# A change to a kernel

A Trainium2 kernel in Tile. Each change is traced through the code before it is run; then its result is given, and at the end why.

## The inputs

From the reference program:

~~~python
kernel_name = 'mk_macaron_d1_jaxref_r4_38c966'
~~~

The reference program's inputs, by name, type and shape:

~~~text
L0_attn_x: float32 [4, 512, 512]
L0_attn_w_in: float32 [2560, 512]
L0_attn_w_out: float32 [512, 512]
L0_ffn_switch_w: float32 [8, 262144]
L0_ffn_switch_b: float32 [8]
L0_ffn_w1: float32 [8, 32, 32]
L0_ffn_b1: float32 [8, 32]
L0_ffn_w2: float32 [8, 32, 32]
L0_ffn_b2: float32 [8, 32]
L0_ffn_w3: float32 [512, 512]
L0_ffn_b3: float32 [512]
~~~

## The kernel

This version passes the check below.

~~~python
from contextlib import ExitStack
import concourse.bass as bass
import concourse.tile as tile
from concourse import mybir
from concourse.masks import make_identity
from concourse._compat import with_exitstack
F32 = mybir.dt.float32
F32R = mybir.dt.float32r
I32 = mybir.dt.int32
AF = mybir.ActivationFunctionType
ALU = mybir.AluOpType
AX = mybir.AxisListType
P = 128
B, S, D = 4, 512, 512
H = 16
HD = D // H
DR = 16
E = 8
NST = S // P
NKC = D // P
CHUNK = 64
LN_EPS = 1e-5
RMS_EPS = 1.1920928955078125e-07
PMIN = 1e-6
RSQRT_SEED = float(0x5F3759DF)
NSET = 2
@with_exitstack
def kernel_body(
    ctx: ExitStack,
    tc: tile.TileContext,
    x: bass.AP,
    w_in: bass.AP,
    w_out: bass.AP,
    switch_w: bass.AP,
    switch_b: bass.AP,
    w1e: bass.AP,
    w2e: bass.AP,
    b12e: bass.AP,
    w3: bass.AP,
    b3: bass.AP,
    out: bass.AP,
):
    nc = tc.nc
    const = ctx.enter_context(tc.tile_pool(name="const", bufs=1))
    big = ctx.enter_context(tc.tile_pool(name="big", bufs=4))
    wts = ctx.enter_context(tc.tile_pool(name="wts", bufs=14))
    stg = ctx.enter_context(tc.tile_pool(name="stg", bufs=2))
    sp = ctx.enter_context(tc.tile_pool(name="sp", bufs=29))
    small = ctx.enter_context(tc.tile_pool(name="small", bufs=2))
    ps_mm = ctx.enter_context(tc.tile_pool(name="ps_mm", bufs=5, space=bass.MemoryType.PSUM))
    ps_aux = ctx.enter_context(tc.tile_pool(name="ps_aux", bufs=3, space=bass.MemoryType.PSUM))
    def mm_bank(name):
        return ps_mm.tile([P, 512], F32, tag="mm", name=name)
    def aux_bank(name):
        return ps_aux.tile([P, 512], F32, tag="aux", name=name)
    def slot(name, dtype=F32):
        return sp.tile([P, 512], dtype, tag="s", name=name)
    x_t = {}
    NPC = D // (2 * HD)
    def load_sw(stage, st):
        t = big.tile([P, NPC, E * 2 * HD], F32, tag="big", name=f"sw{stage}_{st}")
        for i in range(0, NPC, 2):
            nc.sync.dma_start(t[:, i : i + 2, :], switch_w[st, :, i : i + 2, :])
        return t.rearrange("p i (e d) -> p i e d", e=E)
    def load_x(st):
        for b in range(B):
            t = const.tile([P, D], F32, tag=f"x{st}_{b}", name=f"x{st}_{b}")
            nc.sync.dma_start(t, x[b, st * P : (st + 1) * P, :])
            x_t[b, st] = t
    sw1 = []
    for xs in ((0,), (1, 2), (3,), ()):
        for st in xs:
            load_x(st)
        sw1.append(load_sw(1, len(sw1)))
    swb = const.tile([P, E], F32, tag="swb", name="swb")
    nc.scalar.dma_start(swb, switch_b.partition_broadcast(P))
    hb3 = const.tile([P, D], F32, tag="hb3", name="hb3")
    nc.scalar.dma_start(hb3, b3.partition_broadcast(P))
    w1_t = const.tile([P, HD, E], F32, tag="w1_t", name="w1_t")
    w2_t = const.tile([P, HD, E], F32, tag="w2_t", name="w2_t")
    b12_t = const.tile([P, 2, E], F32, tag="b12_t", name="b12_t")
    for j in range(4):
        r = slice(j * HD, (j + 1) * HD)
        nc.scalar.dma_start(w1_t[r], w1e)
        nc.scalar.dma_start(w2_t[r], w2e)
        nc.scalar.dma_start(b12_t[r], b12e)
    ident = const.tile([P, P], F32, tag="ident", name="ident")
    make_identity(nc, ident)
    ones = const.tile([P, P], F32, tag="ones", name="ones")
    nc.gpsimd.memset(ones, 1.0)
    rms_eps = const.tile([P, 1], F32, tag="rms_eps", name="rms_eps")
    nc.gpsimd.memset(rms_eps, RMS_EPS)
    two = const.tile([P, 1], F32, tag="two", name="two")
    nc.gpsimd.memset(two, 2.0)
    lower = const.tile([P, E, E], F32, tag="lower", name="lower")
    nc.gpsimd.memset(lower, 1.0)
    nc.gpsimd.affine_select(
        out=lower,
        in_=lower,
        pattern=[[1, E], [-1, E]],
        compare_op=ALU.is_gt,
        fill=0.0,
        base=0,
        channel_multiplier=0,
    )
    diag = const.tile([P, DR], F32, tag="diag", name="diag")
    nc.vector.tensor_reduce(
        diag, ident.rearrange("p (j d i) -> p d j i", d=DR, i=2), AX.XY, ALU.add
    )
    head = const.tile([P, 4], F32, tag="head", name="head")
    nc.vector.tensor_reduce(head, ident.rearrange("p (j d) -> p j d", d=HD), AX.X, ALU.add)
    pair = const.tile([P, 2], F32, tag="pair", name="pair")
    nc.vector.tensor_add(pair, head[:, 0:2], head[:, 2:4])
    batch = {n: const.tile([P, n], F32, tag=f"batch{n}", name=f"batch{n}") for n in (2, 4)}
    rows = ident.rearrange("p (a d i) -> p a i d", a=2, i=2)
    for a in range(2):
        nc.vector.tensor_reduce(batch[4][:, 2 * a : 2 * a + 2], rows[:, a], AX.X, ALU.add)
    nc.vector.tensor_add(batch[2], batch[4][:, 0:2], batch[4][:, 2:4])
    hm = const.tile([P, 4, 8], F32, tag="hm", name="hm")
    nc.vector.tensor_scalar(
        hm, head.unsqueeze(2).to_broadcast([P, 4, 8]), 1.0 / HD, None, ALU.mult
    )
    spread = const.tile([P, B, 4, HD], F32R, tag="spread", name="spread")
    for b in range(B):
        nc.vector.tensor_copy(
            spread[:, b],
            ident[:, b * HD : (b + 1) * HD]
            .rearrange("p (j r) -> p j r", r=8)[:, :, 0:1]
            .to_broadcast([P, 4, HD]),
        )
    nc.gpsimd.tensor_scalar(hb3, hb3, 0.5, None, ALU.mult)
    bds = []
    for i in range(NSET):
        hi = const.tile([P, 2, P], F32R, tag=f"bdh{i}", name=f"bdh{i}")
        lo = const.tile([P, 2, P], F32R, tag=f"bdl{i}", name=f"bdl{i}")
        w2d = const.tile([P, 2, HD], F32, tag=f"bd2{i}", name=f"bd2{i}")
        for t in (hi, lo, w2d):
            nc.gpsimd.memset(t.bitcast(F32) if t.dtype == F32R else t, 0.0)
        bds.append((hi, lo, w2d))
    def split(src, hi, lo, lo_engine):
        nc.scalar.copy(hi, src)
        lo_engine.tensor_tensor(lo, src, hi, ALU.subtract)
    def load_split(src, name):
        f = stg.tile([P, 512], F32, tag="stg", name=f"{name}_f")
        nc.sync.dma_start(f, src)
        hi = wts.tile([P, 512], F32R, tag="w", name=f"{name}_h")
        lo = wts.tile([P, 512], F32R, tag="w", name=f"{name}_l")
        split(f, hi, lo, nc.gpsimd)
        return hi, lo
    def mm3(ps, a, b, first, last):
        (ah, al), (bh, bl) = a, b
        nc.tensor.matmul(ps, lhsT=ah, rhs=bh, start=first, stop=False)
        nc.tensor.matmul(ps, lhsT=ah, rhs=bl, start=False, stop=False)
        nc.tensor.matmul(ps, lhsT=al, rhs=bh, start=False, stop=last)
    class Norm:
        def __init__(self, srcs, name):
            self.srcs = srcs
            self.r, self.nb = layer_norm(srcs, name)
        def apply(self, i, out, cols=slice(None)):
            nc.scalar.activation(
                out,
                self.srcs[i][:, cols],
                AF.Identity,
                bias=self.nb[:, i : i + 1],
                scale=self.r[:, i : i + 1],
            )
    def layer_norm(srcs, name):
        mv = small.tile([P, 4, 2], F32, tag="mv", name=f"mv_{name}")
        for i, src in enumerate(srcs):
            stats = small.tile([P, nc.vector.BN_STATS_DIM], F32, tag="stats", name=f"st_{name}_{i}")
            nc.vector.bn_stats(stats, src)
            nc.vector.bn_aggr(mv[:, i, :], stats)
        v = small.tile([P, 4], F32, tag="ln_v", name=f"v_{name}")
        nc.vector.tensor_scalar(v, mv[:, :, 1], LN_EPS, None, ALU.add)
        r = small.tile([P, 4], F32, tag="ln_r", name=f"r_{name}")
        nc.vector.tensor_scalar(
            r.bitcast(I32), v.bitcast(I32), -0.5, RSQRT_SEED, ALU.mult, ALU.add
        )
        t = small.tile([P, 4], F32, tag="ln_t", name=f"t_{name}")
        for _ in range(3):
            nc.vector.tensor_mul(t, r, r)
            nc.vector.scalar_tensor_tensor(t, t, -0.5, v, ALU.mult, ALU.mult)
            nc.vector.scalar_tensor_tensor(r, t, 1.5, r, ALU.add, ALU.mult)
        nb = small.tile([P, 4], F32, tag="ln_n", name=f"n_{name}")
        nc.vector.scalar_tensor_tensor(nb, mv[:, :, 0], -1.0, r, ALU.mult, ALU.mult)
        return r, nb
    class Features:
        def __init__(self, xls, name, keep):
            self.xls, self.name, self.keep = xls, name, keep
            self.X = big.tile([P, 2, NKC, S], F32R, tag="big", name=f"X_{name}")
            self.kept = []
        def chunk(self, kc):
            tp = aux_bank(f"tp_{self.name}_{kc}")
            for st in range(NST):
                nc.tensor.transpose(
                    tp[:, st * P : (st + 1) * P], self.xls(st, kc), ident
                )
            split(tp, self.X[:, 0, kc, :], self.X[:, 1, kc, :], nc.vector)
            if self.keep:
                xf = slot(f"xf_{self.name}_{kc}")
                nc.scalar.copy(xf, tp)
                self.kept.append(xf)
        def part(self, kc):
            return self.X[:, 0, kc, :], self.X[:, 1, kc, :]
    class Router:
        def __init__(self, stage, bs):
            self.stage, self.bs = stage, bs
            self.acc = mm_bank(f"acc{stage}")
        def tokens(self, st, sw):
            pairs = self.bs[::2]
            ng = 4 // len(pairs)
            n = D // DR // ng
            for gg in range(n):
                for q in range(4):
                    g = gg * ng + q % ng
                    half, gh = divmod(g, D // DR // 2)
                    sub = D // DR // NPC
                    nc.tensor.matmul(
                        self.acc[q * HD : (q + 1) * HD, : E * DR],
                        lhsT=xp[pairs[q // ng], st, half][:, gh * HD : (gh + 1) * HD],
                        rhs=sw[:, g // sub, :, g % sub * DR : (g % sub + 1) * DR],
                        start=(st == 0 and gg == 0),
                        stop=(st == NST - 1 and gg == n - 1),
                    )
        def finish(self):
            return select(self.stage, self.bs, self.acc)
    def select(stage, bs, acc):
        nb = len(bs)
        block = batch[nb]
        picked = slot(f"picked{stage}")[:, : E * DR].rearrange("p (e d) -> p e d", d=DR)
        nc.vector.tensor_mul(
            picked,
            acc[:, : E * DR].rearrange("p (e d) -> p e d", d=DR),
            diag.unsqueeze(1).to_broadcast([P, E, DR]),
        )
        part = small.tile([P, E], F32, tag="part", name=f"part{stage}")
        nc.vector.tensor_reduce(part, picked, AX.X, ALU.add)
        partb = small.tile([P, nb, E], F32, tag="partb", name=f"partb{stage}")
        nc.vector.tensor_mul(
            partb,
            part.unsqueeze(1).to_broadcast([P, nb, E]),
            block.unsqueeze(2).to_broadcast([P, nb, E]),
        )
        lg = aux_bank(f"lg{stage}")
        nc.tensor.matmul(
            lg[:, : nb * E],
            lhsT=ones,
            rhs=partb.rearrange("p b e -> p (b e)"),
            start=True,
            stop=True,
        )
        probs = small.tile([P, nb, E], F32, tag="probs", name=f"probs{stage}")
        nc.vector.tensor_add(
            probs,
            lg[:, : nb * E].rearrange("p (b e) -> p b e", e=E),
            swb.unsqueeze(1).to_broadcast([P, nb, E]),
        )
        red = small.tile([P, nb], F32, tag="red", name=f"max{stage}")
        nc.vector.tensor_reduce(red, probs, AX.X, ALU.max)
        nc.vector.tensor_sub(probs, probs, red.unsqueeze(2).to_broadcast([P, nb, E]))
        nc.scalar.activation(probs, probs, AF.Exp)
        rsum = small.tile([P, nb], F32, tag="red", name=f"sum{stage}")
        nc.vector.tensor_reduce(rsum, probs, AX.X, ALU.add)
        nc.vector.reciprocal(rsum, rsum)
        nc.vector.tensor_mul(probs, probs, rsum.unsqueeze(2).to_broadcast([P, nb, E]))
        before = small.tile([P, nb, E, E], F32, tag="before", bufs=1, name=f"before{stage}")
        tied = small.tile([P, nb, E, E], F32, tag="tied", bufs=1, name=f"tied{stage}")
        rank = small.tile([P, nb, E], F32, tag="rank", name=f"rank{stage}")
        other = probs.unsqueeze(2).to_broadcast([P, nb, E, E])
        own = probs.unsqueeze(3).to_broadcast([P, nb, E, E])
        nc.vector.tensor_tensor(tied, other, own, ALU.is_equal)
        nc.vector.tensor_tensor(before, other, own, ALU.is_gt)
        nc.vector.tensor_mul(tied, tied, lower.unsqueeze(1).to_broadcast([P, nb, E, E]))
        nc.vector.tensor_add(before, before, tied)
        nc.vector.tensor_reduce(rank, before, AX.X, ALU.add)
        hot = small.tile([P, 2, nb, E], F32, tag="hot", name=f"hot{stage}")
        for k in range(2):
            nc.vector.tensor_scalar(hot[:, k], rank, float(k), None, ALU.is_equal)
        mix = small.tile([P, nb, 3, E], F32, tag="mix", name=f"mix{stage}")
        nc.vector.tensor_scalar(mix[:, :, 0], hot[:, 1], pair[:, 1:2], None, ALU.mult)
        nc.vector.scalar_tensor_tensor(
            mix[:, :, 0], hot[:, 0], pair[:, 0:1], mix[:, :, 0], ALU.mult, ALU.add
        )
        nc.vector.tensor_mul(mix[:, :, 1], mix[:, :, 0], probs)
        nc.vector.tensor_add(mix[:, :, 2], hot[:, 0], hot[:, 1])
        nc.vector.tensor_mul(mix[:, :, 2], mix[:, :, 2], probs)
        bprod = small.tile([P, nb, 2, E], F32, tag="bprod", name=f"bprod{stage}")
        nc.vector.tensor_mul(
            bprod, mix[:, :, 0::2, :], b12_t.unsqueeze(1).to_broadcast([P, nb, 2, E])
        )
        biases = small.tile([P, nb, 2], F32, tag="biases", name=f"biases{stage}")
        nc.vector.tensor_reduce(biases, bprod, AX.X, ALU.add)
        return {b: (hot[:, :, i], mix[:, i], biases[:, i]) for i, b in enumerate(bs)}
    nset = [0]
    def choose(stage, b, chosen):
        hot, mix, biases = chosen
        hi, lo, w2d = bds[nset[0] % NSET]
        nset[0] += 1
        prod = slot(f"prod{stage}_{b}").rearrange("p (k f e) -> p k f e", k=2, e=E)
        nc.vector.tensor_mul(
            prod,
            w1_t.unsqueeze(1).to_broadcast([P, 2, HD, E]),
            hot.unsqueeze(2).to_broadcast([P, 2, HD, E]),
        )
        sel = small.tile([P, 2 * HD], F32, tag="sel", name=f"sel{stage}_{b}")
        nc.vector.tensor_reduce(sel.rearrange("p (k f) -> p k f", k=2), prod, AX.X, ALU.add)
        prod2 = slot(f"prod2{stage}_{b}")[:, : HD * E].rearrange("p (f e) -> p f e", e=E)
        nc.vector.tensor_mul(
            prod2, w2_t, mix[:, 1].unsqueeze(1).to_broadcast([P, HD, E])
        )
        sel2 = small.tile([P, HD], F32, tag="sel2", name=f"sel2{stage}_{b}")
        nc.vector.tensor_reduce(sel2, prod2, AX.X, ALU.add)
        for j in range(4):
            r = slice(j * HD, (j + 1) * HD)
            cols = slice(j % 2 * 2 * HD, (j % 2 + 1) * 2 * HD)
            split(sel[r], hi[r, j // 2, cols], lo[r, j // 2, cols], nc.vector)
        for j in range(2):
            r = slice(j * 2 * HD, (j + 1) * 2 * HD)
            nc.gpsimd.tensor_copy(w2d[r, j, :], sel2[r])
        return hi, lo, w2d, biases
    def load_w3(stage):
        return [load_split(w3[kc], f"w3{stage}_{kc}") for kc in range(NKC)]
    class Ffn:
        def __init__(self, stage, b, xls, last):
            self.stage, self.b, self.last = stage, b, last
            self.feat = Features(xls, f"f{stage}_{b}", True)
            self.hs = {}
            self.oT = []
        def choose(self, chosen):
            self.hi, self.lo, self.w2d, self.biases = choose(self.stage, self.b, chosen)
        def hidden(self, hc):
            self.hs[hc] = []
            for u in range(2):
                n = f"{self.stage}_{self.b}_{hc}_{u}"
                ph = mm_bank(f"ph{n}")
                mm3(ph, (self.hi[:, u, :], self.lo[:, u, :]), self.feat.part(hc), True, True)
                h = wts.tile([P, 512], F32, tag="w", name=f"h{n}")
                nc.scalar.activation(h, ph, AF.Gelu, bias=self.biases[:, 0:1])
                self.hs[hc].append(h)
        def mixed(self, hc):
            n = f"{self.stage}_{self.b}_{hc}"
            po = mm_bank(f"po{n}")
            for u, h in enumerate(self.hs.pop(hc)):
                nc.tensor.matmul(
                    po[u * 2 * HD : (u + 1) * 2 * HD, :],
                    lhsT=self.w2d.rearrange("p h d -> p (h d)"),
                    rhs=h,
                    start=True,
                    stop=True,
                )
            o = self.feat.kept[hc]
            nc.vector.scalar_tensor_tensor(o, po, self.biases[:, 1:2], o, ALU.add, ALU.add)
            oh = slot(f"oh{n}", F32R)
            ol = slot(f"ol{n}", F32R)
            split(o, oh, ol, nc.vector)
            self.oT.append((oh, ol))
        def project(self, w3s, sts=range(NST)):
            b = self.b
            for st in sts:
                t = slice(st * P, (st + 1) * P)
                py = mm_bank(f"py{self.stage}_{b}_{st}")
                for kc in range(NKC):
                    oh, ol = self.oT[kc]
                    mm3(py, (oh[:, t], ol[:, t]), w3s[kc], kc == 0, kc == NKC - 1)
                xs = x_t[b, st]
                nc.vector.scalar_tensor_tensor(xs, py, 0.5, xs, ALU.mult, ALU.add)
                if self.last:
                    nc.sync.dma_start(out[b, t, :], xs)
    def add_b3(b, st):
        nc.gpsimd.tensor_add(x_t[b, st], x_t[b, st], hb3)
    start_t = const.tile([P, S], F32, tag="start", name="start_t")
    nc.gpsimd.memset(start_t, 0.0)
    def load_wi(c, which):
        return load_split(w_in[c, which], f"wi{c}_{which}")
    def proj(name, w, X):
        wh, wl = (t.rearrange("p (k m) -> p k m", k=NKC) for t in w)
        ps = mm_bank(name)
        for kc in range(NKC):
            mm3(
                ps,
                (wh[:, kc, :], wl[:, kc, :]),
                (X[:, 0, kc, :], X[:, 1, kc, :]),
                kc == 0,
                kc == NKC - 1,
            )
        return ps
    class Chunk:
        def __init__(self, c):
            self.c = c
            self.wq = load_wi(c, 0)
            self.qs, self.ys, self.ta, self.v, self.g = {}, {}, {}, {}, {}
        def q(self, b, X):
            c = self.c
            if b == 0:
                self.ms = aux_bank(f"ms{c}")
            pq = proj(f"pq_{c}_{b}", self.wq, X)
            q = slot(f"q_{c}_{b}")
            nc.scalar.copy(q, pq)
            sq = slot(f"sq_{c}_{b}")
            nc.scalar.activation(sq, pq, AF.Square)
            nc.tensor.matmul(
                self.ms[b * HD : (b + 1) * HD, :],
                lhsT=hm.rearrange("p j r -> p (j r)"),
                rhs=sq,
                start=True,
                stop=True,
            )
            self.qs[b] = q
        def norm(self):
            c = self.c
            rq = slot(f"rq_{c}")
            nc.scalar.activation(rq, self.ms, AF.Sqrt, bias=rms_eps)
            nc.vector.reciprocal(rq, rq)
            self.rh = slot(f"rh_{c}", F32R)
            self.rl = slot(f"rl_{c}", F32R)
            split(rq, self.rh, self.rl, nc.vector)
        def load(self):
            self.w = {i: load_wi(self.c, i) for i in (1, 3, 2, 4)}
            self.wo = load_split(w_out[self.c], f"wo{self.c}")
        def memory(self, b, X):
            self.keys(b, X)
            self.values(b, X)
            self.gates(b, X)
        def keys(self, b, X):
            n = f"{self.c}_{b}"
            pk = proj(f"pk_{n}", self.w[1], X)
            t = slot(f"t_{n}")
            nc.scalar.activation(t, pk, AF.Tanh)
            pa = proj(f"pa_{n}", self.w[3], X)
            a = slot(f"a_{n}")
            nc.scalar.activation(a, pa, AF.Sigmoid, bias=two)
            self.ta[b] = (t, a)
        def values(self, b, X):
            n = f"{self.c}_{b}"
            pv = proj(f"pv_{n}", self.w[2], X)
            v = slot(f"v_{n}")
            nc.scalar.copy(v, pv)
            self.v[b] = v
        def gates(self, b, X):
            n = f"{self.c}_{b}"
            v = self.v[b]
            rb = aux_bank(f"rb_{n}")
            lhsT = spread[:, b].rearrange("p j d -> p (j d)")
            nc.tensor.matmul(rb, lhsT=lhsT, rhs=self.rh, start=True, stop=False)
            nc.tensor.matmul(rb, lhsT=lhsT, rhs=self.rl, start=False, stop=True)
            q = self.qs[b]
            nc.vector.tensor_mul(q, rb, q)
            pg = proj(f"pg_{n}", self.w[4], X)
            gate = slot(f"g_{n}")
            nc.scalar.activation(gate, pg, AF.Sigmoid)
            nc.gpsimd.tensor_mul(q, q, gate)
            nc.scalar.activation(gate, pg, AF.Sigmoid, scale=-1.0)
            nc.gpsimd.tensor_mul(gate, gate, v)
            self.g[b] = gate
        def scan(self, b):
            n = f"{self.c}_{b}"
            t, a = self.ta.pop(b)
            v, q, gate = self.v.pop(b), self.qs.pop(b), self.g.pop(b)
            nc.vector.tensor_scalar(a, a, 0.9995, 0.6, ALU.min, ALU.max)
            nc.vector.tensor_copy(
                start_t.rearrange("p (n c) -> p n c", c=CHUNK)[:, :, 0:1],
                a.rearrange("p (n c) -> p n c", c=CHUNK)[:, :, 0:1],
            )
            prefix = slot(f"prefix_{n}")
            nc.vector.tensor_tensor_scan(prefix, a, start_t, 0.0, ALU.mult, ALU.max)
            nc.vector.scalar_tensor_tensor(t, t, 1.0 / PMIN, v, ALU.mult, ALU.mult)
            nc.vector.scalar_tensor_tensor(t, prefix, PMIN, t, ALU.min, ALU.mult)
            nc.vector.tensor_tensor_scan(t, a, t, 0.0, ALU.mult, ALU.add)
            nc.vector.tensor_mul(t, t, q)
            nc.vector.tensor_add(t, t, gate)
            yh = slot(f"yh_{n}", F32R)
            yl = slot(f"yl_{n}", F32R)
            split(t, yh, yl, nc.vector)
            self.ys[b] = (yh, yl)
        def output(self, b):
            yh, yl = self.ys.pop(b)
            for st in range(NST):
                r = slice(st * P, (st + 1) * P)
                pz = aux_bank(f"pz_{self.c}_{b}_{st}")
                mm3(pz, (yh[:, r], yl[:, r]), self.wo, True, True)
                xs = x_t[b, st]
                nc.vector.tensor_add(xs, pz, xs)
    xp = {}
    fs = {}
    def new_xp(stage, bp, st):
        for half in range(2):
            xp[bp, st, half] = slot(f"xp{stage}_{bp}_{st}_{half}")
    def apply_xp(norm, i, b, st):
        for half in range(2):
            cols = slice(half * (D // 2), (half + 1) * (D // 2))
            norm.apply(i, xp[b // 2 * 2, st, half][:, b % 2 :: 2], cols)
        add_b3(b, st)
    def new_ffn(stage, b):
        tiles = {(st, half): xp[b // 2 * 2, st, half] for st in range(NST) for half in range(2)}
        def cols(st, kc):
            return tiles[st, kc // 2][:, kc % 2 * 2 * P + b % 2 : (kc % 2 + 1) * 2 * P : 2]
        fs[stage, b] = Ffn(stage, b, cols, stage == 2)
    def norm_attention(b):
        norm = Norm([x_t[b, st] for st in range(NST)], f"a_{b}")
        xls = []
        for st in range(NST):
            xl = slot(f"xl_{b}_{st}")
            norm.apply(st, xl)
            xls.append(xl)
        return lambda st, kc: xls[st][:, kc * P : (kc + 1) * P]
    def norm_ffn2(b):
        norm = Norm([x_t[b, st] for st in range(NST)], f"r2_{b}")
        for st in range(NST):
            if b % 2 == 0:
                new_xp(2, b, st)
            apply_xp(norm, st, b, st)
    def features(stage, b):
        new_ffn(stage, b)
        for kc in range(NKC):
            fs[stage, b].feat.chunk(kc)
    r1 = Router("1", list(range(B)))
    for st in range(NST):
        norm = Norm([x_t[b, st] for b in range(B)], f"r1_{st}")
        for b in range(B):
            if b % 2 == 0:
                new_xp(1, b, st)
            apply_xp(norm, b, b, st)
    for st in range(NST):
        r1.tokens(st, sw1[st])
        if st and st < 3:
            features(1, st - 1)
    chosen = r1.finish()
    fs[1, 0].choose(chosen[0])
    features(1, 2)
    w3s = load_w3(1)
    c0 = Chunk(0)
    As = {}
    def ffn_units(stage, before, after):
        n = B * NKC
        for u in range(n + 2):
            b, hc = divmod(u, NKC)
            before(u)
            if u < n:
                fs[stage, b].hidden(hc)
            if u == 0:
                new_ffn(stage, 3)
            if u < NKC:
                fs[stage, 3].feat.chunk(hc)
            if 1 <= u <= n:
                fs[stage, (u - 1) // NKC].mixed((u - 1) % NKC)
            if hc == 1 and b + 1 < B:
                fs[stage, b + 1].choose(chosen[b + 1])
            if hc == 1 and b >= 1:
                fs[stage, b - 1].project(w3s)
            after(u)
    def before(u):
        b, hc = divmod(u - 8, NKC)
        if b >= 0:
            if hc == 0:
                As[b] = Features(axl[b], f"a_{b}", False)
            As[b].chunk(hc)
    axl = {}
    def after(u):
        b, hc = divmod(u - 5, NKC)
        if b >= 0 and hc == 0:
            axl[b] = norm_attention(b)
    ffn_units(1, before, after)
    c0.q(0, As[0].X)
    As[2].chunk(2)
    As[2].chunk(3)
    c0.q(1, As[1].X)
    c0.q(2, As[2].X)
    As[3] = Features(axl[3], "a_3", False)
    for kc in range(NKC):
        As[3].chunk(kc)
    c0.q(3, As[3].X)
    ch = c0
    for c in range(NKC - 1):
        ch.norm()
        ch.load()
        for b in range(B):
            ch.memory(b, As[b].X)
            if b:
                ch.output(b - 1)
            ch.scan(b)
        nxt = Chunk(c + 1)
        for b in range(B):
            nxt.q(b, As[b].X)
            if b == 1:
                ch.output(3)
        ch = nxt
    ch.norm()
    ch.load()
    r20 = Router("20", [0, 1])
    ch.memory(0, As[0].X)
    ch.scan(0)
    sw = [load_sw("20", 0)]
    ch.memory(1, As[1].X)
    sw.append(load_sw("20", 1))
    ch.output(0)
    norm_ffn2(0)
    ch.scan(1)
    ch.memory(2, As[2].X)
    sw.append(load_sw("20", 2))
    ch.output(1)
    norm_ffn2(1)
    ch.scan(2)
    w3s = load_w3(2)
    ch.keys(3, As[3].X)
    ch.values(3, As[3].X)
    for st in range(NST):
        if st == 3:
            sw.append(load_sw("20", 3))
        r20.tokens(st, sw[st])
    chosen = r20.finish()
    ch.gates(3, As[3].X)
    features(2, 0)
    features(2, 1)
    fs[2, 0].choose(chosen[0])
    ch.scan(3)
    ch.output(2)
    sw = [load_sw("22", st) for st in range(NST)]
    norm_ffn2(2)
    def hidden(u):
        fs[2, u // NKC].hidden(u % NKC)
    def mixed(u):
        fs[2, u // NKC].mixed(u % NKC)
    hidden(0)
    for u in range(1, 3):
        hidden(u)
        mixed(u - 1)
    fs[2, 1].choose(chosen[1])
    hidden(3)
    mixed(2)
    ch.output(3)
    norm_ffn2(3)
    for u in range(4, 6):
        hidden(u)
        mixed(u - 1)
    fs[2, 0].project(w3s)
    r22 = Router("22", [2, 3])
    for st in range(NST):
        r22.tokens(st, sw[st])
    chosen = r22.finish()
    for u in range(6, 8):
        hidden(u)
        mixed(u - 1)
    features(2, 2)
    mixed(7)
    fs[2, 2].choose(chosen[2])
    fs[2, 1].project(w3s)
    features(2, 3)
    fs[2, 3].choose(chosen[3])
    hidden(8)
    for u in range(9, B * NKC):
        hidden(u)
        mixed(u - 1)
        if u == 13:
            fs[2, 2].project(w3s)
    mixed(B * NKC - 1)
    fs[2, 3].project(w3s)
def kernel(
    L0_attn_x,
    L0_attn_w_in,
    L0_attn_w_out,
    L0_ffn_switch_w,
    L0_ffn_switch_b,
    L0_ffn_w1,
    L0_ffn_b1,
    L0_ffn_w2,
    L0_ffn_b2,
    L0_ffn_w3,
    L0_ffn_b3,
):
    import numpy as np
    import concourse.bacc as bacc
    from concourse.bass_utils import run_bass_kernel_spmd
    w_in = (
        np.asarray(L0_attn_w_in)
        .reshape(5, NKC, P, NKC, P)
        .transpose(1, 0, 4, 3, 2)
        .reshape(NKC, 5, P, D)
    )
    w_out = np.asarray(L0_attn_w_out).T.reshape(NKC, P, D)
    switch_w = (
        np.asarray(L0_ffn_switch_w)
        .reshape(E, NST, P, D // (2 * HD), 2 * HD)
        .transpose(1, 2, 3, 0, 4)
        .reshape(NST, P, D // (2 * HD), E * 2 * HD)
    )
    w1 = np.asarray(L0_ffn_w1).transpose(2, 1, 0)
    w2 = np.asarray(L0_ffn_w2).transpose(2, 1, 0)
    b12 = np.stack([np.asarray(L0_ffn_b1).T, np.asarray(L0_ffn_b2).T], axis=1)
    w3 = np.asarray(L0_ffn_w3).T.reshape(NKC, P, D)
    nc = bacc.Bacc("TRN2", target_bir_lowering=False, num_devices=1)
    arrays, args = {}, []
    for name, a in (
        ("x", L0_attn_x),
        ("w_in", w_in),
        ("w_out", w_out),
        ("switch_w", switch_w),
        ("switch_b", L0_ffn_switch_b),
        ("w1", w1),
        ("w2", w2),
        ("b12", b12),
        ("w3", w3),
        ("b3", L0_ffn_b3),
    ):
        a = np.ascontiguousarray(a)
        arrays[f"in_{name}"] = a
        args.append(
            nc.dram_tensor(f"in_{name}", a.shape, mybir.dt.from_np(a.dtype), kind="ExternalInput").ap()
        )
    args.append(nc.dram_tensor("out_0", (B, S, D), F32, kind="ExternalOutput").ap())
    with tile.TileContext(nc) as tc:
        kernel_body(tc, *args)
    r = run_bass_kernel_spmd(nc, [arrays], core_ids=[0])
    return r.results[0]["out_0"]
~~~

## The check

Each version is built for the chip and then run in the instruction-level simulator with its race detector on. The run must end, and the outputs must be finite and agree with the reference within bounds. A version can fail by a data race, a semaphore race, a deadlock, NaN or inf, wrong values, a read of memory that it has not written, or a refusal by the build. The simulator fills memory that was never written with NaN and refuses most reads of bytes that still belong to an earlier tile. Tile gives a tile its slot at its first write; tiles of one tag take their slots in the order in which the code first writes them, while other ready work may be reordered; a deadlock over slots is found when the kernel is built. The race detector takes semaphore waits and drains, with what follows from them, as order. Queue order serves between TensorE's matmuls and transposes, except in the row-tile case below; on another engine it does not order a compute instruction's write after an earlier compute instruction's read, whatever the distance. It also counts as data races, when nothing orders them, two engines on one PSUM bank and 32-partition quadrant, reads included; two matmuls from different row tiles of one tiling mode into one bank and quadrant; and two Pool instructions in which different Q7 cores both read or both write the same 16 partitions, the cores being counted from each operand's start partition. A wait on an engine's compute instruction covers its earlier compute instructions. Most reads of SBUF or PSUM bytes last written under another tensor's name are refused, padding included.

## Change 1, to the kernel above

~~~diff
--- before.py
+++ after.py
@@ -139,7 +139,7 @@
         bds.append((hi, lo, w2d))
     def split(src, hi, lo, lo_engine):
         nc.scalar.copy(hi, src)
-        lo_engine.tensor_tensor(lo, src, hi, ALU.subtract)
+        return lo_engine.tensor_tensor(lo, src, hi, ALU.subtract)
     def load_split(src, name):
         f = stg.tile([P, 512], F32, tag="stg", name=f"{name}_f")
         nc.sync.dma_start(f, src)
@@ -155,14 +155,16 @@
     class Norm:
         def __init__(self, srcs, name):
             self.srcs = srcs
-            self.r, self.nb = layer_norm(srcs, name)
+            self.r, self.nb, self.last = layer_norm(srcs, name)
         def apply(self, i, out, cols=slice(None)):
-            nc.scalar.activation(
-                out,
-                self.srcs[i][:, cols],
-                AF.Identity,
-                bias=self.nb[:, i : i + 1],
-                scale=self.r[:, i : i + 1],
+            tc.keep_in_program_order(
+                nc.scalar.activation(
+                    out,
+                    self.srcs[i][:, cols],
+                    AF.Identity,
+                    bias=self.nb[:, i : i + 1],
+                    scale=self.r[:, i : i + 1],
+                )
             )
     def layer_norm(srcs, name):
         mv = small.tile([P, 4, 2], F32, tag="mv", name=f"mv_{name}")
@@ -182,8 +184,8 @@
             nc.vector.scalar_tensor_tensor(t, t, -0.5, v, ALU.mult, ALU.mult)
             nc.vector.scalar_tensor_tensor(r, t, 1.5, r, ALU.add, ALU.mult)
         nb = small.tile([P, 4], F32, tag="ln_n", name=f"n_{name}")
-        nc.vector.scalar_tensor_tensor(nb, mv[:, :, 0], -1.0, r, ALU.mult, ALU.mult)
-        return r, nb
+        last = nc.vector.scalar_tensor_tensor(nb, mv[:, :, 0], -1.0, r, ALU.mult, ALU.mult)
+        return r, nb, last.ins
     class Features:
         def __init__(self, xls, name, keep):
             self.xls, self.name, self.keep = xls, name, keep
@@ -224,6 +226,9 @@
                     )
         def finish(self):
             return select(self.stage, self.bs, self.acc)
+    def load_table(func, src):
+        t = small.tile([P, 1], F32, tag="table", name=f"table_{func.name}")
+        tc.keep_in_program_order(nc.scalar.activation(t, src, func))
     def select(stage, bs, acc):
         nb = len(bs)
         block = batch[nb]
@@ -259,6 +264,8 @@
         nc.vector.tensor_reduce(red, probs, AX.X, ALU.max)
         nc.vector.tensor_sub(probs, probs, red.unsqueeze(2).to_broadcast([P, nb, E]))
         nc.scalar.activation(probs, probs, AF.Exp)
+        if stage == "1":
+            load_table(AF.Gelu, probs[:, 0, 0:1])
         rsum = small.tile([P, nb], F32, tag="red", name=f"sum{stage}")
         nc.vector.tensor_reduce(rsum, probs, AX.X, ALU.add)
         nc.vector.reciprocal(rsum, rsum)
@@ -313,11 +320,11 @@
         for j in range(4):
             r = slice(j * HD, (j + 1) * HD)
             cols = slice(j % 2 * 2 * HD, (j % 2 + 1) * 2 * HD)
-            split(sel[r], hi[r, j // 2, cols], lo[r, j // 2, cols], nc.vector)
+            last = split(sel[r], hi[r, j // 2, cols], lo[r, j // 2, cols], nc.vector)
         for j in range(2):
             r = slice(j * 2 * HD, (j + 1) * 2 * HD)
             nc.gpsimd.tensor_copy(w2d[r, j, :], sel2[r])
-        return hi, lo, w2d, biases
+        return hi, lo, w2d, biases, last.ins
     def load_w3(stage):
         return [load_split(w3[kc], f"w3{stage}_{kc}") for kc in range(NKC)]
     class Ffn:
@@ -327,7 +334,8 @@
             self.hs = {}
             self.oT = []
         def choose(self, chosen):
-            self.hi, self.lo, self.w2d, self.biases = choose(self.stage, self.b, chosen)
+            self.hi, self.lo, self.w2d, self.biases, last = choose(self.stage, self.b, chosen)
+            return last
         def hidden(self, hc):
             self.hs[hc] = []
             for u in range(2):
@@ -352,7 +360,7 @@
             nc.vector.scalar_tensor_tensor(o, po, self.biases[:, 1:2], o, ALU.add, ALU.add)
             oh = slot(f"oh{n}", F32R)
             ol = slot(f"ol{n}", F32R)
-            split(o, oh, ol, nc.vector)
+            split(o, oh, ol, nc.gpsimd)
             self.oT.append((oh, ol))
         def project(self, w3s, sts=range(NST)):
             b = self.b
@@ -509,6 +517,7 @@
             if b % 2 == 0:
                 new_xp(2, b, st)
             apply_xp(norm, st, b, st)
+        return norm.last
     def features(stage, b):
         new_ffn(stage, b)
         for kc in range(NKC):
@@ -520,13 +529,14 @@
             if b % 2 == 0:
                 new_xp(1, b, st)
             apply_xp(norm, b, b, st)
+    load_table(AF.Exp, two)
     for st in range(NST):
         r1.tokens(st, sw1[st])
         if st and st < 3:
             features(1, st - 1)
     chosen = r1.finish()
-    fs[1, 0].choose(chosen[0])
-    features(1, 2)
+    with tc.issue_after(fs[1, 0].choose(chosen[0])):
+        features(1, 2)
     w3s = load_w3(1)
     c0 = Chunk(0)
     As = {}
@@ -557,13 +567,14 @@
     axl = {}
     def after(u):
         b, hc = divmod(u - 5, NKC)
-        if b >= 0 and hc == 0:
+        if 0 <= b < 3 and hc == 0:
             axl[b] = norm_attention(b)
     ffn_units(1, before, after)
-    c0.q(0, As[0].X)
     As[2].chunk(2)
     As[2].chunk(3)
+    c0.q(0, As[0].X)
     c0.q(1, As[1].X)
+    axl[3] = norm_attention(3)
     c0.q(2, As[2].X)
     As[3] = Features(axl[3], "a_3", False)
     for kc in range(NKC):
@@ -598,8 +609,8 @@
     ch.memory(2, As[2].X)
     sw.append(load_sw("20", 2))
     ch.output(1)
-    norm_ffn2(1)
-    ch.scan(2)
+    with tc.issue_after(norm_ffn2(1)):
+        ch.scan(2)
     w3s = load_w3(2)
     ch.keys(3, As[3].X)
     ch.values(3, As[3].X)
@@ -610,28 +621,31 @@
     chosen = r20.finish()
     ch.gates(3, As[3].X)
     features(2, 0)
-    features(2, 1)
     fs[2, 0].choose(chosen[0])
+    ch.output(2)
     ch.scan(3)
-    ch.output(2)
-    sw = [load_sw("22", st) for st in range(NST)]
-    norm_ffn2(2)
+    sw = [load_sw("22", st) for st in range(2)]
     def hidden(u):
         fs[2, u // NKC].hidden(u % NKC)
     def mixed(u):
         fs[2, u // NKC].mixed(u % NKC)
+    new_ffn(2, 1)
     hidden(0)
     for u in range(1, 3):
+        for kc in range(2 * u - 2, 2 * u):
+            fs[2, 1].feat.chunk(kc)
         hidden(u)
         mixed(u - 1)
-    fs[2, 1].choose(chosen[1])
+    ch.output(3)
     hidden(3)
     mixed(2)
-    ch.output(3)
-    norm_ffn2(3)
+    fs[2, 1].choose(chosen[1])
+    norm_ffn2(2)
     for u in range(4, 6):
         hidden(u)
         mixed(u - 1)
+    sw += [load_sw("22", st) for st in range(2, NST)]
+    norm_ffn2(3)
     fs[2, 0].project(w3s)
     r22 = Router("22", [2, 3])
     for st in range(NST):
~~~

### Trace

1. The hunks, in order.
 - `split` returns the subtract instruction.
 - `Norm` keeps `last`; `apply` wraps its ACTIVATE in `tc.keep_in_program_order`; `layer_norm` returns `last.ins`.
 - New `load_table` adds tag "table" ([P,1], pool `small`). It is called with Gelu in `select` for stage "1" and with Exp on `two` after the first norms.
 - `choose` returns its last DVE subtract; `Ffn.choose` passes it on.
 - `mixed` moves `ol` from DVE to Pool.
 - `norm_ffn2` returns `norm.last`.
 - `features(1, 2)` and `ch.scan(2)` go inside `tc.issue_after`.
 - `norm_attention(3)` moves between `c0.q(1)` and `c0.q(2)`; chunks 2 and 3 of `As[2]` move ahead of `c0.q(0)`.
 - Stage 2 reorders `output(2)`, `scan(3)`, the "22" loads, the chunks of `fs[2, 1]`, `output(3)`, `choose(chosen[1])` and the norms of batches 2 and 3. Tags "big", "s", "w", "aux" and "mm" are affected.

2. Python values. `choose` returns five items and `Ffn.choose` unpacks five. `last` is bound by `for j in range(4)`. Every `split` there uses `nc.vector`, so the edge's engine is DVE. `norm_ffn2` defines `norm` before `return norm.last`. `load_table` is defined before `r1.finish()` calls `select`. The names resolve.

3. `load_table`. The output `t` is only written. Its sources are `two`, filled by the memset of 2.0, and `probs[:, 0, 0:1]`, written just before by the Exp ACTIVATE. The later `tensor_mul(probs, ...)` is a write after this read on another engine, and Tile tracks it as an access of `probs`. The operands are [128,1] SBUF on ScalarE. Values are exp(2) and Gelu of a number in (0,1], so finite.

4. Is there room for "table"? Bytes per partition: big 4×16384 = 65536; wts 28672; stg 4096; sp 29×2048 = 59392; const about 47192; small about 5776. The sum is 210664. Rounding small tiles up to 32 bytes adds about 312, and "table" adds 64, giving about 211040. The Trainium skill's page on SBUF gives about 208 KiB usable, 212992 bytes. It fits.

5. `split(o, oh, ol, nc.gpsimd)`. `po` is in PSUM, which Pool cannot touch, but `o` is `self.feat.kept[hc]`, an SBUF slot; `oh` and `ol` are SBUF slots too. `load_split` uses the same F32/F32R form on Pool. Could two Q7 cores meet on one partition group? All three operands start at partition 0 and span 128, so core k keeps partitions 16k to 16k+15. `oh` is written by ACT and read by Pool, a cross-engine dependence that Tile waits on. Closed, against Pool instructions whose operands also start at partition 0.

6. Does `issue_after(choose(1,0))` form a slot cycle? The block's DVE work is the `lo` subtracts of `features(1, 2)`. Their `tp` banks are held until those subtracts run, and those now follow `choose`. `choose` follows `select`, which needs an aux bank for `lg1`. The code writes `lg1` before any `tp_f1_2`, so `lg1` gets its bank first; no later aux tile stands in front of `choose`. `prod` and `prod2` also precede the new `xf` slots. No cycle.

7. `issue_after(norm_ffn2(1))`. The edge goes from the DVE work of `scan(2)` to the last DVE instruction of norm r2_1. That one needs `x_t[1]`, hence `output(1)`, hence `scan(1)`, all earlier. It needs tags `mv` and `ln_*` with two slots: r2_0 and r2_1 sit there together, a_3 being long applied. It needs nothing that `scan(2)` frees.

8. The moved attention norm. `after` now acts at u = 5, 9, 13 only. `axl[3]` is set after `ffn_units`, where `project` of batch 3 ran at u = 17 (b=4, hc=1), so `x_t[3]` is complete. `Features(axl[3], ...)` comes later. `before` reaches u = 17 with `As[2].chunk(1)`, so chunks 2 and 3 are still owed and precede `c0.q(2)`. After u = 17 the FFN holds no "s" slots, so four `xl` and the q tiles fit in 29.

9. "big" in stage 2, four slots. After r20 and `gates(3)` the sw20 tiles and `As[3].X` are free. X_f2_0, sw22_0, sw22_1 and X_f2_1 fill four. sw22_2 is asked for after `hidden(5)` and takes X_f2_0's slot, freed at `hidden(3)`. sw22_3 needs another: `r22.tokens(0, sw[0])` or `hidden(7)` frees one. Do these depend on sw22_3? tokens(0) reads sw22_0 and xp of batches 2 and 3; the norms need no big slot; `hidden(7)` reads X_f2_1. Neither stands behind that DMA. X_f2_2 then follows freed tiles.

10. "s" in stage 2. After `gates(3)`: t, a, v, q, gate of batch 3 (5), xp 8, ys2 2 = 15. `features(2, 0)` makes 19, `choose` 21 briefly, `output(2)` leaves 17, `scan(3)` peaks at 18 and leaves 14. Chunks 0 and 1 of `fs[2, 1]`: 16, then 12 as half 0 of xp is freed. `mixed(0)` 13; chunks 2 and 3: 15, then 11. `mixed(1)` 12, `output(3)` 10, `mixed(2)` 11, `choose(1)` 13 briefly. `norm_ffn2(2)` adds 8: 19. `mixed(3)` and `mixed(4)`: 21. `project` releases 8. Later peaks reach 22. The limit of 29 is not met.

11. "w" in stage 2. `load_w3(2)` finds 10 tiles live, so two pairs load and the rest wait for `keys(3)`, which is independent of them. At `hidden(1)`: w3 8, wo 2, h 4 = 14, exactly full; `mixed(0)` frees two. `output(3)` then frees wo.

12. Order of values. `output(2)` pops `ys[2]`, set by `scan(2)`. `scan(3)` precedes `output(3)`, which precedes `norm_ffn2(3)`; `output(2)` precedes `norm_ffn2(2)`. `new_ffn(2, 1)` captures xp of pair 0, still the stage 2 tiles, with odd columns written by `norm_ffn2(1)`. All four of its chunks precede `hidden(4)`. `choose(chosen[1])` writes set 1 before `hidden(4)`; `choose(chosen[2])` comes after the last reads of set 0 at u = 3. `hot20` and `biases20` survive, since `select("22")` takes the other slot.

13. `keep_in_program_order` chains the ACTIVATEs of each norm in code order. Each finds its slots from earlier lines (steps 8 and 10), and the waits in steps 9 and 11 are not members of the chain. The helper's body is not printed.

14. Forecast: a pass. The riskiest new access is the late pair of sw22 loads, closed by `r22.tokens(st, sw[st])` on sw22_0, which needs no later big tile; next is the Pool subtract, with its SBUF operands starting at partition 0.

Verdict before the run: it passes the check (chance of passing: 88 in 100).

### Result

The version passed the check.

## Why change 1 passed

A near version deadlocked:

~~~text
DeadlockException: Deadlock detected!
Tile tp_f2_1_3_4210 (needed by I-4211, InstMatmult from kernel.py::197) is waiting for a slot of tag 'aux' of pool 'ps_aux' (bufs=3); all of that tag's slots are held by tp_f2_1_0_4163, tp_f2_1_1_4172, tp_f2_1_2_4201.
Tile X_f2_1_4150 (needed by I-4168, InstTensorCopy from kernel.py::141) is waiting for a slot of tag 'big' of pool 'big' (bufs=4); all of that tag's slots are held by sw22_0_4130, sw22_1_4135, sw22_2_4140, sw22_3_4145.
If the tiles on a line above must be live at the same time, raise bufs= for their tag or give some of them another tag.
  line 723, in kernel: with tile.TileContext(nc) as tc:
~~~

From that version to this one:

~~~diff
--- before.py
+++ after.py
@@ -625,5 +625,5 @@
     ch.output(2)
     ch.scan(3)
-    sw = [load_sw("22", st) for st in range(NST)]
+    sw = [load_sw("22", st) for st in range(2)]
     def hidden(u):
         fs[2, u // NKC].hidden(u % NKC)
@@ -645,4 +645,5 @@
         hidden(u)
         mixed(u - 1)
+    sw += [load_sw("22", st) for st in range(2, NST)]
     norm_ffn2(3)
     fs[2, 0].project(w3s)
~~~

The place that could most easily break is tag `big`, with four slots. `sw = [load_sw("22", st) for st in range(2)]` keeps it right: X_f2_0, sw22_0, sw22_1 and X_f2_1 fill the four, and the later pair is first written after X_f2_1.

The near version loaded all four sw22 tiles there. Its message shows them holding every `big` slot while X_f2_1 waits, so X_f2_0 had already been released. X_f2_1 is written by `split` in the chunks of `fs[2, 1]`. Without it, tp_f2_1_0, tp_f2_1_1 and tp_f2_1_2 keep all three `aux` banks.

The sw22 tiles are freed by `r22.tokens(st, sw[st])`, which reads the normed batch 3. That needs `ch.output(3)`, whose `pz` tiles come behind the tp tiles in `aux`. The message names the two waits; this closing link is read from the code.

Now `sw += [load_sw("22", st) for st in range(2, NST)]` comes later: sw22_2 takes X_f2_0's slot after `hidden(3)`, and sw22_3 a slot that tokens(0) or `hidden(7)` frees. Neither needs sw22_3. The deciding rule, first writes of one tag in code order, comes from the stated check; the slot counts come from the code.

On a chip. No chip run of this version is shown, and a pass in the simulator leaves that open.

The trace in hindsight. The forecast was right. Step 9 decided it: it counts X_f2_0, sw22_0, sw22_1 and X_f2_1 into four slots and finds that tokens(0) does not need sw22_3. It did not follow the `aux` side, where tp tiles stuck behind X_f2_1 would block `output(3)`. The recounts agree: 47192 bytes of const, 210664 in all before "table", peaks of 18 to 22 "s" slots, and 14 "w" tiles at `hidden(1)`. Step 13 rests on a helper whose body is left out, and says so. The pass settles, for the build and the simulator, that this helper, the two `issue_after` edges and the SBUF total cause no failure.

To carry over. When loads are moved ahead of another tile of the same tag, count that tag's slots in first-write order, and check that what frees the loaded tiles does not sit behind the displaced tile, including through a second tag such as the PSUM banks feeding it.
